# A change to a kernel

A Trainium2 kernel in raw Bass. Each change is traced through the code before it is run; then its result is given, and at the end why.

## The inputs

From the reference program:

~~~python
kernel_name = 'mk_perceiver_d4_seqx_r8_8bc615'
~~~

The reference program's inputs, by name, type and shape:

~~~text
x: float32 [64, 32, 128]
ctx_1024: float32 [64, 257, 128]
mask_BxSxS2_bk1: bool [64, 32, 257]
mask_Bx1xSxS2_bf1: bool [64, 1, 32, 257]
L0_xattn_W_Q: float32 [1024, 128]
L0_xattn_b_Q: float32 [1024]
L0_xattn_W_K: float32 [1024, 128]
L0_xattn_b_K: float32 [1024]
L0_xattn_W_V: float32 [1024, 128]
L0_xattn_b_V: float32 [1024]
L0_xattn_W_out: float32 [128, 1024]
L0_xattn_b_out: float32 [128]
L0_attn_Wq: float32 [128, 1024]
L0_attn_bq: float32 [1024]
L0_attn_Wk: float32 [128, 1024]
L0_attn_bk: float32 [1024]
L0_attn_Wv: float32 [128, 1024]
L0_attn_bv: float32 [1024]
L0_attn_Wo: float32 [1024, 128]
L0_attn_bo: float32 [128]
L0_attn_W1: float32 [128, 512]
L0_attn_b1: float32 [512]
L0_attn_W2: float32 [512, 128]
L0_attn_b2: float32 [128]
L0_attn_g1: float32 [128]
L0_attn_be1: float32 [128]
L0_attn_g2: float32 [128]
L0_attn_be2: float32 [128]
L0_ffn_k0: bool [256, 512]
L0_ffn_k1: bool [512, 512]
L0_ffn_k2: bool [512, 128]
L0_ffn_s0: float32 []
L0_ffn_s1: float32 []
L0_ffn_s2: float32 []
L1_xattn_Wq: float32 [128, 128]
L1_xattn_bq: float32 [128]
L1_xattn_Wk: float32 [128, 128]
L1_xattn_bk: float32 [128]
L1_xattn_Wv: float32 [128, 128]
L1_xattn_bv: float32 [128]
L1_xattn_Wo: float32 [128, 128]
L1_xattn_bo: float32 [128]
L1_attn_norm_w: float32 [128]
L1_attn_norm_b: float32 [128]
L1_attn_qkv_w: float32 [384, 128]
L1_attn_qkv_b: float32 [384]
L1_attn_proj_w: float32 [128, 128]
L1_attn_proj_b: float32 [128]
L1_ffn_Wg: float32 [8, 128, 128]
L1_ffn_Wu: float32 [8, 128, 128]
L1_ffn_Wd: float32 [8, 128, 128]
L1_ffn_Wr: float32 [128, 8]
L1_ffn_temperature: float32 [1]
L2_xattn_Wq: float32 [32, 128]
L2_xattn_bq: float32 [32]
L2_xattn_Wk: float32 [32, 128]
L2_xattn_bk: float32 [32]
L2_xattn_Wv: float32 [128, 128]
L2_xattn_bv: float32 [128]
L2_attn_Wq: float32 [128, 128]
L2_attn_bq: float32 [128]
L2_attn_Wkv_down: float32 [128, 32]
L2_attn_bkv_down: float32 [32]
L2_attn_Wkv_up: float32 [32, 256]
L2_attn_bkv_up: float32 [256]
L2_attn_Wo: float32 [128, 128]
L2_attn_bo: float32 [128]
L2_ffn_Wc: float32 [128, 32, 4]
L2_ffn_bc: float32 [32, 4]
L2_ffn_W1: float32 [32, 4, 128, 32]
L2_ffn_b1: float32 [32, 4, 32]
L2_ffn_W2: float32 [32, 4, 128, 32]
L2_ffn_b2: float32 [32, 4, 128]
L3_xattn_Wq: float32 [128, 128]
L3_xattn_Wk: float32 [128, 8]
L3_xattn_Wv: float32 [128, 8]
L3_xattn_Wp: float32 [128, 128]
L3_xattn_bp: float32 [128]
L3_attn_in_proj_w: float32 [384, 128]
L3_attn_in_proj_b: float32 [384]
L3_attn_out_proj_w: float32 [128, 128]
L3_attn_out_proj_b: float32 [128]
L3_attn_Qp_w: float32 [64, 128]
L3_attn_Qp_b: float32 [64]
L3_attn_Kp_w: float32 [64, 128]
L3_attn_Kp_b: float32 [64]
L3_attn_Vp_w: float32 [128, 128]
L3_attn_Vp_b: float32 [128]
L3_attn_lam: float32 []
L3_attn_ff1_w: float32 [512, 128]
L3_attn_ff1_b: float32 [512]
L3_attn_ff2_w: float32 [128, 512]
L3_attn_ff2_b: float32 [128]
L3_attn_ln1_g: float32 [128]
L3_attn_ln1_b: float32 [128]
L3_attn_ln2_g: float32 [128]
L3_attn_ln2_b: float32 [128]
L3_ffn_gru_w_ih: float32 [3072, 128]
L3_ffn_gru_w_hh: float32 [3072, 1024]
L3_ffn_expr_w: float32 [1024, 128]
L3_ffn_ctx_w: float32 [1024, 128]
L3_ffn_ctx_b: float32 [1024]
L3_ffn_gate_w: float32 [8, 256, 128]
L3_ffn_up_w: float32 [8, 256, 128]
L3_ffn_down_w: float32 [8, 128, 256]
L3_ffn_shared_gate_w: float32 [256, 128]
L3_ffn_shared_up_w: float32 [256, 128]
L3_ffn_shared_down_w: float32 [128, 256]
~~~

## The kernel

This version passes the check below. Parts that the changes do not touch are left out, as marked.

~~~python
from contextlib import ExitStack
import numpy as np
import concourse.bass as bass
from concourse import mybir
F32 = mybir.dt.float32
BF16 = mybir.dt.bfloat16
U8 = mybir.dt.uint8
ALU = mybir.AluOpType
ACT = mybir.ActivationFunctionType
AX = mybir.AxisListType
P = 128
BATCH = 64
# ... lines 13 to 18 left out
R4 = 4 * P
# ... lines 20 to 37 left out
class Signal:
    def __init__(self, prog, name, total, unit=1):
        self.prog, self.name, self.key, self.total, self.unit = prog, name, SHARED.get(name, name), total, unit
        self.sem, self.base = prog.counter(name, total * unit)
        self.count = 0
    def up(self):
        self.count += 1
        return self.sem
    def wait_ge(self, e, n):
        assert n <= self.total, (self.name, n, self.total)
        if n > 0 and self.prog.seen.get((id(e), self.key), 0) < self.base + n * self.unit:
            self.prog.seen[id(e), self.key] = self.base + n * self.unit
            e.wait_ge(self.sem, self.base + n * self.unit)
class Program:
    def __init__(self, nc, ctx, a):
# ... lines 53 to 55 left out
        self.X = self.fixed("X", [P, NTOK])
# ... lines 57 to 60 left out
        self.rstd = self.fixed("rstd", [P, NT])
        self.stats = self.fixed("stats", [P, NT * 6])
        self.moments = self.fixed("moments", [P, NT * 2])
        self.banks = ctx.enter_context(nc.psum_tensor("banks", [P, 8 * 512], F32))
        self.bank = [self.banks[:, 512 * n:512 * n + 512] for n in range(8)]
# ... lines 66 to 81 left out
    def norm_statistics(self, e, layer, q):
# ... lines 83 to 89 left out
        var = self.moments[:, 8 * q:8 * q + 8].rearrange("p (t two) -> p t two", two=2)[:, :, 1]
        e.tensor_scalar(self.rstd[:, 4 * q:4 * q + 4], var, 1e-5, None, ALU.add).then_inc(self.measured.up(), 1)
    def norm_root(self, e, layer, q):
        r = self.rstd[:, 4 * q:4 * q + 4]
        self.measured.wait_ge(e, 4 * layer + q + 1)
        e.activation(r, r, ACT.Sqrt).then_inc(self.rooted.up(), 1)
    def norm_rows(self, e, layer, q):
        r = self.rstd[:, 4 * q:4 * q + 4]
        self.rooted.wait_ge(e, 4 * layer + q + 1)
        e.reciprocal(r, r)
        e.drain()
        for t in range(4 * q, 4 * q + 4):
            e.tensor_scalar(self.y[:, t * P:(t + 1) * P], self.X[:, t * P:(t + 1) * P], self.moments[:, 2 * t:2 * t + 1], self.rstd[:, t:t + 1],
                            ALU.subtract, ALU.mult).then_inc(self.rowed.up(), 1)
# ... lines 104 to 113 left out
class Stage:
    TURN_BANKS = (0, 1, 2, 3)
    def __init__(self, prog, prefix):
        self.prog, self.nc, self.bank, self.index = prog, prog.nc, prog.bank, len(prog.stages)
# ... lines 118 to 123 left out
    def sb(self, name, shape, dt=F32):
        n = size_of(shape, dt)
        at = self.prog.low + self.used if self.left else self.prog.high - self.used - n
        self.used += n
        assert self.used <= self.prog.high - self.prog.low, (name, self.used)
        return self.prog.place(name, shape, dt, at)
# ... lines 130 to 212 left out
class Norm4:
    def __init__(self, stage, times):
        self.stats, self.mv, self.rstd = stage.sb("stats4", [P, 24]), stage.sb("mv4", [P, 8]), stage.sb("rstd4", [P, 4])
        self.var, self.std = stage.sig("norm4_var", times), stage.sig("norm4_std", times)
    def start_dve(self, e, src):
# ... lines 218 to 220 left out
        for u in range(4):
            e.bn_aggr(self.mv[:, 2 * u:2 * u + 2], self.stats[:, u * 6:u * 6 + 6])
        e.drain()
        var = self.mv[:, :].rearrange("p (t two) -> p t two", two=2)[:, :, 1]
        e.tensor_scalar(self.rstd[:, :], var, 1e-5, None, ALU.add).then_inc(self.var.up(), 1)
    def moments_dve(self, e, src, u):
        e.bn_stats(self.stats[:, u * 6:u * 6 + 6], src[:, u * P:(u + 1) * P])
        e.drain()
        e.bn_aggr(self.mv[:, 2 * u:2 * u + 2], self.stats[:, u * 6:u * 6 + 6])
    def variance_dve(self, e):
        var = self.mv[:, :].rearrange("p (t two) -> p t two", two=2)[:, :, 1]
        e.tensor_scalar(self.rstd[:, :], var, 1e-5, None, ALU.add).then_inc(self.var.up(), 1)
    def act(self, e):
        self.var.wait_ge(e, self.std.count + 1)
        e.activation(self.rstd[:, :], self.rstd[:, :], ACT.Sqrt).then_inc(self.std.up(), 1)
# ... lines 236 to 241 left out
    def rows_dve(self, e, src, dst):
        self.std.wait_ge(e, self.var.count)
        e.reciprocal(self.rstd[:, :], self.rstd[:, :])
        e.drain()
        for u in range(4):
            e.tensor_scalar(dst[:, u * P:(u + 1) * P], src[:, u * P:(u + 1) * P], self.mv[:, 2 * u:2 * u + 1],
                            self.rstd[:, u:u + 1], ALU.subtract, ALU.mult)
class SoftmaxCrossAttention(Stage):
# ... lines 250 to 310 left out
    def pe(self, e):
        p, bank = self.prog, self.bank
# ... lines 313 to 315 left out
        for h in range(0, H, 2):
            s = slice(h // 2 * P, h // 2 * P + P)
# ... lines 318 to 375 left out
    def fold(self, e, first, left, right, done, quarters):
        for q in quarters:
            for r in range(4):
                s = slice((4 * q + r) * P, (4 * q + r + 1) * P)
                for half in range(2):
                    rows = slice(64 * half, 64 * half + 64)
# ... lines 382 to 436 left out
        bank = self.bank
# ... lines 438 to 491 left out
        bank = self.bank
# ... lines 493 to 554 left out
    def inverses(self, e, g):
# ... lines 556 to 558 left out
        e.reciprocal(self.rinv[v][:, :], self.rows_sum[v][:, :]).then_inc(self.inverted.up(), 1)
# ... lines 560 to 649 left out
class HeadCrossAttention(Stage):
    X_BANK, T_BANK, AV, RING, PROBS, V_RING = 4, 5, 7, 4, 5, 7
    BIG = 2.0 ** 100
    def __init__(self, prog, prefix, mats, biases, scale, mask=None, masked_to=None):
# ... lines 654 to 705 left out
        p, bank = self.prog, self.bank
# ... lines 707 to 777 left out
    def scores(self, e, g):
# ... lines 779 to 784 left out
        for r in range(4):
            rows = slice(32 * r, 32 * r + 32)
# ... lines 787 to 789 left out
        if masked:
            self.mask_mapped.wait_ge(e, t + 1)
            for r in range(4):
                rows = slice(32 * r, 32 * r + 32)
# ... lines 794 to 812 left out
    def turn_last(self, e, t):
        self.last_taken.wait_ge(e, BPT * (t + 1))
        self.take_x(e, self.diag_ready, t + 1)
        for c in range(4):
            rows = slice(32 * c, 32 * c + 32)
# ... lines 818 to 829 left out
        bank = self.bank
# ... lines 831 to 887 left out
        p, bank = self.prog, self.bank
# ... lines 889 to 968 left out
    def inverses(self, e, g):
# ... lines 970 to 972 left out
        e.reciprocal(self.rinv[v][:, :], self.rows_sum[v][:, :]).then_inc(self.inverted.up(), 1)
# ... lines 974 to 1099 left out
            self.load_context(e, g)
        self.head_made.wait_ge(e, 1)
        self.v_stored.wait_ge(e, 1)
        self.load_values(e, 0)
        for t in range(2, NT):
            self.load_mask(e, t)
            for b in range(BPT):
                self.load_context(e, BPT * t + b)
            self.load_values(e, t - 1)
        self.load_values(e, NT - 1)
    def load_mask(self, e, t):
        if self.mask is None:
            return
        self.mask_mapped.wait_ge(e, t)
        for f in range(4):
            e.dma_start(self.mask_u8[32 * f:32 * f + 32, :].rearrange("q (b s) -> q b s", b=BPT),
                        self.mask[BPT * t:BPT * (t + 1), :, :].rearrange("b q s -> q b s")).then_inc(self.mask_loaded.up(), 16)
    def load_values(self, e, t):
        self.output_done.wait_ge(e, t - 1)
        for r in range(4):
            e.dma_start(self.v_last[t % 2][32 * r:32 * r + BPT * 4, :],
                        self.v_dram[BPT * 4 * t:BPT * 4 * (t + 1), r * P:(r + 1) * P]).then_inc(self.v_loaded[t % 2].up(), 16)
    def load_context(self, e, g):
        n = g % self.RING
        self.kv_mm.wait_ge(e, g - self.RING + 1)
        e.dma_start(self.kvT[n][:, :], self.ctx_T[g]).then_inc(self.kv_loaded[n].up(), 16)
def same_batch(e, t, value):
    e.memset(t[:, :], 0.0)
    e.drain()
    for b in range(BPT):
        e.memset(t[b * SEQ:(b + 1) * SEQ, b * SEQ:(b + 1) * SEQ], value)
class L0Attention(Stage):
    C, DH, ROUNDS = 8, 64, NT // 4
    CHUNK_AT = {2: 0, 3: 1, 4: 2, 5: 3, 6: 4}
    VALUES, TURNS = 2, 3
    def __init__(self, prog, prefix):
        super().__init__(prog, prefix)
        w, sb, sig = self.w, self.sb, self.sig
        self.Wq, self.Wk, self.Wv, self.Wo = (self.rows(n, w[n]) for n in ("Wq", "Wk", "Wv", "Wo"))
        self.W1, self.W2 = self.rows("W1", w["W1"]), self.rows("W2", w["W2"])
        self.bq, self.bk, self.b1 = (self.columns(n, w[n]) for n in ("bq", "bk", "b1"))
        self.g1_col, self.be1_col = self.columns("g1_col", w["g1"]), self.columns("be1_col", w["be1"])
        self.bv, self.bo, self.b2, self.g1, self.be1, self.g2, self.be2 = (
            self.broadcast_row(n, w[n]) for n in ("bv", "bo", "b2", "g1", "be1", "g2", "be2"))
        self.end_of_weights()
        C, DH, N = self.C, self.DH, self.ROUNDS
        self.feat = [[sb("qf", [P, C * R4]), sb("kf", [P, C * R4])] for _ in range(2)]
        self.ex = [sb("ex", [P, R4]) for _ in range(4)]
        self.vext, self.o_tok = ([sb(n, [P, wd]) for _ in range(2)] for n, wd in (("vext", H * (DH + 1)), ("o_tok", H * DH)))
        self.att = [sb("att", [P, 2 * P]) for _ in range(2)]
        self.rec = [sb("rec", [P, H]) for _ in range(2)]
        self.oT = [sb("oT", [P, H * DH]) for _ in range(2)]
        self.s1, self.x1T, self.s2 = (sb(n, [P, R4]) for n in ("s1", "x1T", "s2"))
        self.y_bo = [sb("y_bo", [P, R4]) for _ in range(2)]
        self.hT = sb("hT", [P, 4 * R4])
        self.be1_b2, self.warm = sb("be1_b2", [P, P]), sb("warm", [P, 1])
        self.norm_signals()
        self.norm = Norm4(self, 2 * N)
        self.be1_b2_ready, self.x_offset = sig("be1_b2_ready", 1), sig("x_offset", N)
        self.feature_mm, self.feature_exp, self.key_relu = sig("feature_mm", 16 * N), sig("feature_exp", 16 * N), sig("key_relu", 8 * N)
        self.feature_ready = sig("feature_ready", 16 * N)
        self.value_mm, self.values_ready = sig("value_mm", 8 * N), sig("values_ready", 8 * N)
        self.weight_mm, self.att_ready = sig("weight_mm", 8 * N), sig("att_ready", 8 * N)
        self.apply_mm, self.o_ready = sig("apply_mm", 16 * N), sig("o_ready", 16 * N)
        self.o_turned, self.oT_ready = sig("o_turned", 8 * N), sig("oT_ready", 8 * N)
        self.y_bo_ready = sig("y_bo_ready", N)
        self.onto_mm, self.bo_added, self.s1_ready = sig("onto_mm", 4 * N), sig("attn_bo_added", 4 * N), sig("s1_normed", N)
        self.x1_turned, self.x1T_ready = sig("x1_turned", N), sig("x1T_ready", N)
        self.w1_mm, self.gelu_ready, self.w2_mm, self.s2_ready = sig("w1_mm", 4 * N), sig("mlp_hidden", 4 * N), sig("w2_mm", N), sig("s2_ready", N)
    def pe(self, e):
        self.norm_pe(e, (0, 1, 2))
        self.weights_wait(e)
        for c in range(self.C):
            self.features(e, 0, c)
            if c == 1:
                self.norm_pe(e, (3,))
        for r in range(self.ROUNDS):
            more = r + 1 < self.ROUNDS
            self.values(e, r, 0, 0)
            self.weights(e, r, 0)
# ... lines 1180 to 1189 stand in the diff
                    self.onto_y(e, r, s - 1)
                self.apply(e, r, u)
                if j == 0 and s:
                    self.project(e, r, s - 1, 1)
                if more and u in self.CHUNK_AT:
                    self.features(e, r + 1, self.CHUNK_AT[u])
            if more:
                self.features(e, r + 1, 5)
            self.project(e, r, 3, 0)
            self.project(e, r, 3, 1)
            self.onto_y(e, r, 3)
            if more:
                self.features(e, r + 1, 6)
            self.turn_x1(e, r)
            self.hidden(e, r)
            if more:
                self.features(e, r + 1, 7)
            self.outward(e, r)
    def feature_bank(self, r, c, t):
        return self.bank[t if r or c % 2 == 0 else 4 + t]
    def features(self, e, r, c):
        f = 16 * r + 2 * c
        for t, W in enumerate((self.Wq, self.Wk)):
            self.n_yT.wait_ge(e, r + t + 1 if r == 0 else 4)
            self.feature_ready.wait_ge(e, f + t - (1 if r else 3))
            e.matmul(self.feature_bank(r, c, t)[:, :], W[:, c * P:(c + 1) * P], self.prog.yT[:, r * R4:(r + 1) * R4],
                     start=True, stop=True).then_inc(self.feature_mm.up(), 1)
    def values(self, e, r, s, n):
        self.values_ready.wait_ge(e, 8 * r + 2 * s + n)
        self.x1T_ready.wait_ge(e, r)
        self.n_yT.wait_ge(e, 4)
        e.matmul(self.bank[self.VALUES][:, :], self.prog.yT[:, r * R4 + s * P:r * R4 + (s + 1) * P],
                 self.Wv[:, n * 512:(n + 1) * 512], start=True, stop=True).then_inc(self.value_mm.up(), 1)
    def weights(self, e, r, u):
        s, j = u // 2, u % 2
        self.feature_ready.wait_ge(e, 16 * (r + 1))
        self.att_ready.wait_ge(e, 8 * r + u)
        self.gelu_ready.wait_ge(e, 4 * r)
        qf, kf = self.feat[r % 2]
        for q in range(4):
            for b in range(BPT):
                at = slice((4 * j + q) * R4 + s * P + b * SEQ, (4 * j + q) * R4 + s * P + (b + 1) * SEQ)
                for odd in range(2):
                    lo = odd * self.DH
                    i = e.matmul(self.bank[4 + odd][b * SEQ:(b + 1) * SEQ, q * SEQ:(q + 1) * SEQ], kf[lo:lo + self.DH, at], qf[lo:lo + self.DH, at],
                                 start=True, stop=True, tile_position=(lo, b * SEQ))
        i.then_inc(self.weight_mm.up(), 1)
    def apply(self, e, r, u):
        s, j, z = u // 2, u % 2, (u // 2) % 2
        self.values_ready.wait_ge(e, 8 * r + 2 * s + 2)
        self.gelu_ready.wait_ge(e, 4 * r)
        self.att_ready.wait_ge(e, 8 * r + u + 1)
        for odd in range(2):
            self.o_ready.wait_ge(e, 16 * r + 2 * u - 2 + odd + 1)
            for q in range(4):
                h = 8 * j + 2 * q + odd
                for b in range(BPT):
                    own = slice(b * SEQ, (b + 1) * SEQ)
                    i = e.matmul(self.bank[6 + odd][own, q * 65:(q + 1) * 65], self.att[u % 2][own, odd * P + q * SEQ:odd * P + (q + 1) * SEQ],
                                 self.vext[z][own, h * 65:(h + 1) * 65], start=True, stop=True, tile_position=(b * SEQ, b * SEQ))
            i.then_inc(self.apply_mm.up(), 1)
    def turns_bank(self, s, n):
        return self.bank[self.VALUES if (s, n) == (3, 1) else self.TURNS]
    def project(self, e, r, s, n):
        self.o_ready.wait_ge(e, 16 * r + 4 * s + 4)
        self.bo_added.wait_ge(e, 4 * r + s)
        self.s2_ready.wait_ge(e, r)
        self.n_yT.wait_ge(e, 4)
        if (s, n) == (3, 1):
            self.values_ready.wait_ge(e, 8 * r + 8)
        else:
            self.oT_ready.wait_ge(e, 8 * r + 2 * s + n)
        for q in range(4):
# ... lines 1263 to 1270 stand in the diff
        self.s1_ready.wait_ge(e, r + 1)
        self.oT_ready.wait_ge(e, 8 * r + 8)
        for s in range(4):
            i = e.transpose(self.bank[self.VALUES][:, s * P:(s + 1) * P], self.s1[:, s * P:(s + 1) * P], self.prog.ident[:, :])
        i.then_inc(self.x1_turned.up(), 1)
    def hidden(self, e, r):
        self.x1T_ready.wait_ge(e, r + 1)
        self.att_ready.wait_ge(e, 8 * r + 8)
        self.o_ready.wait_ge(e, 16 * r + 16)
        for c in range(4):
            e.matmul(self.bank[4 + c][:, :], self.W1[:, c * P:(c + 1) * P], self.x1T[:, :], start=True, stop=True).then_inc(self.w1_mm.up(), 1)
    def outward(self, e, r):
        self.gelu_ready.wait_ge(e, 4 * r + 4)
        self.bo_added.wait_ge(e, 4 * r + 4)
        for s in range(4):
            for c in range(4):
                i = e.matmul(self.bank[self.TURNS][:, s * P:(s + 1) * P], self.hT[:, c * R4 + s * P:c * R4 + (s + 1) * P],
                             self.W2[:, c * P:(c + 1) * P], start=c == 0, stop=c == 3)
        i.then_inc(self.w2_mm.up(), 1)
    def act(self, e):
        self.norm_act_yT(e, (0, 1))
        self.norm_act_std(e)
        self.norm_act_yT(e, (2,))
        self.weights_wait(e)
        for c in range(self.C):
            self.exp_features(e, 0, c)
            if c == 1:
                self.norm_act_yT(e, (3,))
        for r in range(self.ROUNDS):
            more = r + 1 < self.ROUNDS
            for u in range(8):
                if u % 2 == 0 and u:
                    self.take_turned(e, r, u // 2 - 1, 0)
                    if r and u == 2:
                        self.norm.act(e)
                    self.take_turned(e, r, u // 2 - 1, 1)
                if more and u in self.CHUNK_AT:
                    self.exp_features(e, r + 1, self.CHUNK_AT[u])
            if more:
                self.exp_feature(e, r + 1, 5, 0)
                self.exp_feature(e, r + 1, 5, 1)
            self.take_turned(e, r, 3, 0)
            if more:
                self.relu_key(e, r + 1, 5)
            self.take_turned(e, r, 3, 1)
            self.load_table(e, ACT.Sqrt)
            self.norm.act(e)
            if more:
                self.exp_feature(e, r + 1, 6, 0)
            else:
                for q in range(3):
                    self.next_root(e, q)
            self.x1_turned.wait_ge(e, r + 1)
            self.w1_mm.wait_ge(e, 4 * r)
            e.activation(self.x1T[:, :], self.bank[self.VALUES][:, :], ACT.Identity, bias=self.be1_col[:, 0:1],
                         scale=self.g1_col[:, 0:1]).then_inc(self.x1T_ready.up(), 1)
            if more:
                self.exp_feature(e, r + 1, 6, 1)
                self.relu_key(e, r + 1, 6)
            self.load_table(e, ACT.Gelu)
            self.w2_mm.wait_ge(e, r)
            for k in range(4):
                self.w1_mm.wait_ge(e, 4 * r + k + 1)
                e.activation(self.hT[:, k * R4:(k + 1) * R4], self.bank[4 + k][:, :], ACT.Gelu,
                             bias=self.b1[:, k:k + 1]).then_inc(self.gelu_ready.up(), 1)
            if more:
                self.exp_features(e, r + 1, 7)
        self.norm.act(e)
    def take_turned(self, e, r, s, n):
        self.o_turned.wait_ge(e, 8 * r + 2 * s + n + 1)
        self.onto_mm.wait_ge(e, 4 * r + s - 1)
        e.copy(self.oT[s % 2][:, n * 512:(n + 1) * 512], self.turns_bank(s, n)[:, :]).then_inc(self.oT_ready.up(), 1)
    def load_table(self, e, function):
        e.activation(self.warm[:, :], self.prog.ones[:, 0:1], function)
    def exp_features(self, e, r, c):
        self.exp_feature(e, r, c, 0)
        self.exp_feature(e, r, c, 1)
        self.relu_key(e, r, c)
    def exp_feature(self, e, r, c, t):
        f, b = 16 * r + 2 * c + t, (self.bq, self.bk)[t]
        self.feature_mm.wait_ge(e, f + 1)
        self.feature_ready.wait_ge(e, f - 3)
        e.activation(self.ex[2 * (c % 2) + t][:, :], self.feature_bank(r, c, t)[:, :], ACT.Exp, bias=b[:, c:c + 1]).then_inc(self.feature_exp.up(), 1)
    def relu_key(self, e, r, c):
        self.feature_exp.wait_ge(e, 16 * r + 2 * c + 2)
        bank = self.feature_bank(r, c, 1)
        e.activation(bank[:, :], bank[:, :], ACT.Relu, bias=self.bk[:, c:c + 1]).then_inc(self.key_relu.up(), 1)
    def dve(self, e):
        self.norm_dve(e)
        for t in self.vext:
            e.memset(t[:, :].rearrange("p (h j) -> p h j", h=H)[:, :, self.DH:], 1.0)
        e.drain()
        self.weights_wait(e)
        for c in range(self.C):
            self.make_features(e, 0, c)
        for r in range(self.ROUNDS):
            more = r + 1 < self.ROUNDS
            self.add_values(e, r, 0, 0)
            self.within_batch(e, r, 0)
            self.add_values(e, r, 0, 1)
            for u in range(8):
                s, j = u // 2, u % 2
                if u < 7:
                    self.within_batch(e, r, u + 1)
                if more and u - 1 in self.CHUNK_AT:
                    self.make_features(e, r + 1, self.CHUNK_AT[u - 1])
                if s < 3:
                    self.add_values(e, r, s + 1, j)
                if j == 1 and s:
                    self.add_y(e, r, s - 1)
                self.over_sums(e, r, u)
                if r:
                    self.second_norm(e, r - 1, u)
            if more:
                self.make_features(e, r + 1, 5)
            self.add_y(e, r, 3)
            self.norm.variance_dve(e)
            self.norm.rows_dve(e, self.s1, self.s1)
            e.drain().then_inc(self.s1_ready.up(), 1)
            if more:
                self.make_features(e, r + 1, 6)
            else:
                for q in range(3):
                    self.next_rows(e, q)
            self.x1_turned.wait_ge(e, r + 1)
            e.tensor_tensor(four(self.s1), four(self.s1), row4(self.g1), ALU.mult)
            e.drain()
            self.be1_b2_ready.wait_ge(e, 1)
            e.tensor_tensor(four(self.s1), four(self.s1), row4(self.be1_b2), ALU.add)
            e.drain()
            if more:
                self.make_features(e, r + 1, 7)
# ... lines 1403 to 1410 stand in the diff
            self.norm.start_dve(e, self.s2)
        if part == 2:
            self.norm.rows_dve(e, self.s2, self.s2)
        if part == 3:
            e.tensor_tensor(four(self.s2), four(self.s2), row4(self.g2), ALU.mult)
        if part == 4:
            self.x_offset.wait_ge(e, r + 1)
            e.tensor_tensor(x, x, self.s2[:, :], ALU.add)
        if part == 5 and r < 3:
            self.next_statistics(e, r)
        e.drain()
    def make_features(self, e, r, c):
        for t in range(2):
            f, bank = 16 * r + 2 * c + t, self.feature_bank(r, c, t)
            self.weight_mm.wait_ge(e, 8 * (r - 1))
            self.feature_exp.wait_ge(e, f + 1)
            if t == 0:
                e.tensor_scalar(bank[:, :], bank[:, :], self.bq[:, c:c + 1], 0.0, ALU.add, ALU.max)
                e.drain()
            else:
                self.key_relu.wait_ge(e, 8 * r + c + 1)
            e.scalar_tensor_tensor(self.feat[r % 2][t][:, c * R4:(c + 1) * R4], self.ex[2 * (c % 2) + t][:, :], 1.0, bank[:, :],
                                   ALU.min, ALU.add).then_inc(self.feature_ready.up(), 1)
    def add_values(self, e, r, s, n):
        self.value_mm.wait_ge(e, 8 * r + 2 * s + n + 1)
        self.apply_mm.wait_ge(e, 16 * r + 4 * (s - 1))
        e.tensor_tensor(self.vext[s % 2][:, :].rearrange("p (h j) -> p h j", h=H)[:, 8 * n:8 * n + 8, 0:self.DH],
                        self.bank[self.VALUES][:, :].rearrange("p (h j) -> p h j", h=8),
                        self.bv[:, n * 512:(n + 1) * 512].rearrange("p (h j) -> p h j", h=8), ALU.add).then_inc(self.values_ready.up(), 1)
    def within_batch(self, e, r, u):
        self.weight_mm.wait_ge(e, 8 * r + u + 1)
        self.apply_mm.wait_ge(e, 16 * r + 2 * (u - 1))
        e.tensor_copy(self.att[u % 2][:, :].rearrange("p (o q) -> p o q", o=2),
                      self.prog.banks[:, 4 * 512:6 * 512].rearrange("p (o q) -> p o q", o=2)[:, :, 0:P]).then_inc(self.att_ready.up(), 1)
    def over_sums(self, e, r, u):
        s, j, z = u // 2, u % 2, (u // 2) % 2
        views = [self.bank[6 + odd][:, 0:4 * 65].rearrange("p (h j) -> p h j", h=4) for odd in range(2)]
        at = lambda odd: slice(4 * (2 * j + odd), 4 * (2 * j + odd) + 4)
        rec = self.rec[z]
        for odd in range(2):
            self.apply_mm.wait_ge(e, 16 * r + 2 * u + odd + 1)
            e.tensor_scalar(rec[:, at(odd)], views[odd][:, :, self.DH], 1e-6, None, ALU.add)
        e.drain()
        e.reciprocal(rec[:, 8 * j:8 * j + 8], rec[:, 8 * j:8 * j + 8])
        e.drain()
        self.o_turned.wait_ge(e, 8 * r + 2 * (s - 1))
        for odd in range(2):
            e.tensor_tensor(self.o_tok[z][:, :].rearrange("p (j r o d) -> p j o r d", j=2, r=4, o=2)[:, j, odd], views[odd][:, :, 0:self.DH],
                            rec[:, at(odd)].unsqueeze(2).to_broadcast([P, 4, self.DH]), ALU.mult).then_inc(self.o_ready.up(), 1)
    def add_y(self, e, r, s):
        at = slice(s * P, (s + 1) * P)
        self.y_bo_ready.wait_ge(e, r + 1)
        self.onto_mm.wait_ge(e, 4 * r + s + 1)
        e.tensor_tensor(self.s1[:, at], self.bank[self.TURNS][:, 0:P], self.y_bo[r % 2][:, at], ALU.add).then_inc(self.bo_added.up(), 1)
        e.drain()
        self.norm.moments_dve(e, self.s1, s)
        e.drain()
    def pool(self, e):
        p = self.prog
        self.weights_wait(e)
        e.tensor_tensor(self.be1_b2[:, :], self.be1[:, :], self.b2[:, :], ALU.add).then_inc(self.be1_b2_ready.up(), 1)
        p.rowed.wait_ge(e, NT * (self.index + 1))
        for r in range(self.ROUNDS):
            at = slice(r * R4, (r + 1) * R4)
            self.bo_added.wait_ge(e, 4 * (r - 1))
            e.tensor_tensor(four(self.y_bo[r % 2]), p.y[:, at].rearrange("p (t d) -> p t d", d=P), row4(self.bo),
                            ALU.add).then_inc(self.y_bo_ready.up(), 1)
            x = p.X[:, at].rearrange("p (t d) -> p t d", d=P)
            e.tensor_tensor(x, x, row4(self.be2), ALU.add).then_inc(self.x_offset.up(), 1)
class L0Ffn(Stage):
    FC, ROUNDS, TURN_BANKS, PARTS = 4, NT // 4, (0, 1, 2, 7), 3
    def __init__(self, prog, prefix):
        super().__init__(prog, prefix)
        w, N, FC = self.w, self.ROUNDS, self.FC
        self.raw = [self.rows(f"k{n}", w[f"k{n}"], U8) for n in range(3)]
        self.scales = self.sb("scales", [P, 3])
        for n in range(3):
            self.more(self.scales[:, n:n + 1], w[f"s{n}"].partition_broadcast(P))
        self.end_of_weights()
        self.W = [self.sb(f"W{n}", [P, c * wd], dt) for n, c, wd, dt in ((0, 2, 512, BF16), (1, 4, 512, BF16), (2, 4, 128, F32))]
# ... lines 1491 to 1501 left out
    def split(self, e, x, rest, low):
        e.tensor_tensor(rest, x, self.high(x), ALU.subtract)
        e.drain()
        return e.tensor_tensor(low, rest, self.high(rest), ALU.subtract)
# ... lines 1506 to 1522 left out
    def first(self, e, r):
        self.signs_ready.wait_ge(e, 1)
        self.y_split.wait_ge(e, r + 1)
        at = slice(r * R4, (r + 1) * R4)
        parts = self.parts(self.prog.yT[:, at], self.y_rest[r % 2][:, :], self.y_low[r % 2][:, :])
        for c in range(self.FC):
            self.n_yT.wait_ge(e, max(r, c % 2) + 1)
            self.relu0.wait_ge(e, self.FC * r + c - 1)
            for n, part in enumerate(parts):
                i = e.matmul(self.bank[c % 2][:, :], self.W[0][:, c * P:(c + 1) * P], part, start=n == 0, stop=n == 2)
            i.then_inc(self.mm0.up(), 1)
    def second(self, e, r):
        FC = self.FC
# ... lines 1536 to 1539 left out
        for c in range(FC):
            self.relu1.wait_ge(e, FC * r + c - 1)
            for k in range(FC):
                self.h_split.wait_ge(e, FC * r + k + 1)
                for n, part in enumerate(self.parts(of(h0, k), of(self.h_rest, k), of(self.h_low, k))):
                    i = e.matmul(self.bank[2 + c % 2][:, :], self.W[1][:, k * 512 + c * P:k * 512 + (c + 1) * P], part,
# ... lines 1546 to 1590 left out
    def split_hidden(self, e, r):
        FC = self.FC
        self.mm1.wait_ge(e, FC * (r - 1))
        for c in range(FC):
            at = slice(c * R4, (c + 1) * R4)
            self.relu0.wait_ge(e, FC * r + c + 1)
            self.split(e, self.h[r % 2][0][:, at], self.h_rest[r % 2][:, at], self.h_low[r % 2][:, at]).then_inc(self.h_split.up(), 1)
# ... lines 1598 to 1604 left out
    def dve(self, e):
# ... lines 1606 to 1608 left out
        e.tensor_tensor(self.W[0][:, 0:512], self.W[0][:, 0:512], self.W[0][:, 512:1024], ALU.subtract).then_inc(self.signs_ready.up(), 1)
# ... lines 1610 to 1630 left out
class L1Attention(Stage):
    GROUPS = NT // 4
    def __init__(self, prog, prefix):
# ... lines 1634 to 1650 left out
        self.attended, self.oT_ready = sig("attended", N), sig("oT_ready", N)
        self.output_done, self.x_offset, self.x_done = sig("output_done", N), sig("x_offset", N), sig("x_done", N)
    def pe(self, e):
        p, bank, N = self.prog, self.bank, self.GROUPS
# ... lines 1655 to 1660 left out
        for step in range(N + 4):
            g = step - 4
            if 0 <= g < N:
                self.oT_ready.wait_ge(e, g + 1)
# ... lines 1665 to 1669 left out
            if 0 <= g < N:
                self.att_ready.wait_ge(e, g + 1)
                self.v_ready.wait_ge(e, g + 1)
                self.oT_ready.wait_ge(e, g)
# ... lines 1674 to 1702 left out
    def act(self, e):
# ... lines 1704 to 1708 left out
        for step in range(N + 4):
            g = step - 3
            if 0 <= g < N:
                self.attended.wait_ge(e, g + 1)
                self.output_done.wait_ge(e, g - 1)
                e.copy(self.oT[g % 2][:, :], self.bank[5][:, :]).then_inc(self.oT_ready.up(), 1)
# ... lines 1715 to 1728 left out
    def tiles_again(self, n):
        return slice(12 * n, 12 + 4 * n)
# ... lines 1731 to 1734 left out
    def again_dve(self, e, n):
        p, at = self.prog, self.tiles_again(n)
        r, rstd = self.again[:, at], p.rstd[:, at]
        var = p.moments[:, 2 * at.start:2 * at.stop].rearrange("p (t two) -> p t two", two=2)[:, :, 1]
        e.tensor_tensor(r, rstd, rstd, ALU.mult)
        e.drain()
        e.tensor_tensor(r, r, var, ALU.mult)
        e.drain()
        e.tensor_scalar(r, r, 1e-5, None, ALU.add).then_inc(self.again_var.up(), 1)
    def again_inverse(self, e, n):
        r = self.again[:, self.tiles_again(n)]
        self.again_std.wait_ge(e, n + 1)
        e.reciprocal(r, r).then_inc(self.again_ready.up(), 1)
    def dve(self, e):
# ... lines 1749 to 1762 left out
        for step in range(N + 4):
            g = step - 4
            if 0 <= g < N:
                self.output_done.wait_ge(e, g + 1)
                x = p.X[:, g * R4:(g + 1) * R4]
                self.x_offset.wait_ge(e, g + 1)
# ... lines 1769 to 1784 left out
    def pool(self, e):
# ... lines 1786 to 1791 left out
        for g in range(self.GROUPS):
# ... lines 1793 to 1797 left out
            e.tensor_tensor(x, x, y_bp[:, :], ALU.add).then_inc(self.x_offset.up(), 1)
# ... lines 1799 to 1805 left out
class L1Ffn(Stage):
    E, I = 8, 128
# ... lines 1808 to 1827 left out
        bank, E, yT = self.bank, self.E, self.prog.yT
# ... lines 1829 to 1876 left out
    def dve(self, e):
        E = self.E
        self.weights_wait(e)
        e.reciprocal(self.temp[:, :], self.temp[:, :]).then_inc(self.temp_ready.up(), 1)
# ... lines 1881 to 1884 left out
        def TS(o, a, s1, s2, p1, p2=None):
            if p2 is None:
                e.tensor_scalar(A[o], A[a], s1, s2, p1)
            else:
                e.tensor_scalar(A[o], A[a], s1, s2, p1, p2)
# ... lines 1890 to 1899 left out
        def RC(o):
            e.reciprocal(A[o], A[o])
# ... lines 1902 to 1906 left out
        e.tensor_scalar(A["dist"], A["inh"], center, None, ALU.subtract).then_inc(self.dist_ready.up(), 1)
# ... lines 1908 to 1932 left out
        TT("fb", "fb", "wz", ALU.subtract)
# ... lines 1934 to 1952 left out
        r, x, X = n // self.E, n % self.E, self.prog.X
# ... lines 1954 to 1994 left out
        p, bank = self.prog, self.bank
# ... lines 1996 to 2101 left out
        bank, scale = self.bank, self.DQ ** -0.5
# ... lines 2103 to 2173 left out
class TurnedHeads:
    def __init__(self, stage, jobs, turn_banks, out_banks, scale, buffers, rows):
        sb, sig = stage.sb, stage.sig
        self.bank, self.turn_banks, self.out_banks, self.scale, self.ident = stage.bank, turn_banks, out_banks, scale, stage.prog.ident
# ... lines 2178 to 2196 left out
    def make_weights(self, e, weights):
# ... lines 2198 to 2200 left out
        for m in range(4):
            e.tensor_copy(own[:, m * P:(m + 1) * P].rearrange("p (g m j) -> p m g j", g=4, m=4)[:, m],
                          weights.rearrange("p (g m j) -> p m g j", g=4, m=4)[:, m])
# ... lines 2204 to 2216 left out
        bank, s = self.bank[self.turn_banks[j % len(self.turn_banks)]], self.s[j % len(self.s)]
# ... lines 2218 to 2227 left out
        bank, pT = self.bank[self.out_banks[j % len(self.out_banks)]], self.pT[j % 2]
# ... lines 2229 to 2238 left out
    def out_dve(self, e, j, out):
        bank, sm = self.bank[self.out_banks[j % len(self.out_banks)]], self.sum[j % 2]
        self.applied.wait_ge(e, j + 1)
        e.reciprocal(sm[:, :], bank[:, P:2 * P])
        e.drain()
        e.tensor_tensor(out, bank[:, 0:P], sm[:, :], ALU.mult).then_inc(self.out_ready.up(), 1)
class LatentHeads(TurnedHeads):
# ... lines 2246 to 2277 left out
        bank, kh = self.bank[self.score_banks[j % 2]], self.kh[j % 2]
# ... lines 2279 to 2285 left out
    def softmax_dve(self, e, j):
        hb = lambda t: t[:, :].rearrange("p (h q) -> p h q", h=H)
        z, bank = j % 2, self.bank[self.score_banks[j % 2]]
# ... lines 2289 to 2294 left out
        e.tensor_tensor(hb(self.s[z]), hb(bank), self.mx[z][:, :].unsqueeze(2).to_broadcast([P, H, SEQ]),
                        ALU.subtract).then_inc(self.s_ready.up(), 1)
# ... lines 2297 to 2300 left out
class L2Attention(Stage):
    DL, RING, PHASES, TURN = 32, 8, 12, 7.5
    def __init__(self, prog, prefix):
# ... lines 2304 to 2330 left out
        (self.q_mm, self.lat_ready, self.q_rot, self.q_ready, self.kv_mm, self.k_rot, self.k_ready, self.ga_ready, self.gate_mm,
         self.gate_ready, self.oT_ready, self.out_mm, self.bo_added, self.x_added) = (
# ... lines 2333 to 2340 left out
    def pe(self, e):
        p, bank, attn = self.prog, self.bank, self.attn
# ... lines 2343 to 2348 left out
        for t, phase, r in self.each((self.TURN, 10, 8, 5, 2, 7, 0)):
# ... lines 2350 to 2383 left out
            if phase == 10:
                self.oT_ready.wait_ge(e, t + 1)
# ... lines 2386 to 2409 left out
    def dve(self, e):
        p, bank, attn = self.prog, self.bank, self.attn
# ... lines 2412 to 2430 left out
        for t, phase, r in self.each((11, 10, 9, 6, 5, 4, 8, 3, 1)):
# ... lines 2432 to 2465 left out
            if phase == 10:
                self.out_mm.wait_ge(e, back)
                e.scalar_tensor_tensor(self.oT[r][:, :], self.gate[r][:, :], 0.5 * 0.2, self.o[r][:, :], ALU.mult, ALU.add).then_inc(self.oT_ready.up(), 1)
# ... lines 2469 to 2483 left out
        attn, X = self.attn, self.prog.X
# ... lines 2485 to 2502 left out
class RowTiledHeads(TurnedHeads):
# ... lines 2504 to 2506 left out
        self.banks = stage.prog.banks
# ... lines 2508 to 2523 left out
    def mask_keys(self, e, r, kT):
        self.scored.wait_ge(e, r)
        for t in range(2):
            x = slice(8 * t, 8 * t + 8)
# ... lines 2528 to 2531 left out
    def scores_pe(self, e, r, qT):
        self.kh_made.wait_ge(e, r + 1)
        self.pT_ready.wait_ge(e, 4 * r)
        for x in range(4 * BPT):
            s, b = x // BPT, x % BPT
            for g in range(4):
                rows = slice(32 * g, 32 * g + 32)
# ... lines 2539 to 2541 left out
    def softmax_dve(self, e, j):
# ... lines 2543 to 2549 left out
        e.tensor_tensor(self.s[n][:, :].rearrange("p (g m k) -> p g m k", g=4, k=SEQ), of_tile,
                        by_group(self.mx[n]).unsqueeze(3).to_broadcast([P, 4, 4, SEQ]), ALU.subtract).then_inc(self.s_ready.up(), 1)
class L3Attention(Stage):
    R, TOP, ROUNDS, W34 = 64, 6, NT // 4, SEQ + 2
    TURN_BANKS = (4, 5, 6, 0)
    OWN_BANKS, V_BANK, X_BANK, HIDDEN, W2_BANK, SPARSE, DENSE, SPARSE_SCORES = (4, 6), 5, 4, (5, 4), 5, 4, 5, 7
    def __init__(self, prog, prefix):
        super().__init__(prog, prefix)
        w, sb, sig, R, N = self.w, self.sb, self.sig, self.R, self.ROUNDS
# ... lines 2559 to 2565 left out
        self.b_out, self.b_f2, self.lam, self.g1, self.be1, self.g2, self.be2 = (
            self.broadcast_row(n, w[s]) for n, s in (("b_out", "out_proj_b"), ("b_f2", "ff2_b"), ("lam", "lam"), ("g1", "ln1_g"),
                                                     ("be1", "ln1_b"), ("g2", "ln2_g"), ("be2", "ln2_b")))
# ... lines 2569 to 2572 left out
        self.norm = Norm4(self, 2 * N)
        self.V2, self.oT, self.s1, self.x1T = (sb(n, [P, R4]) for n in ("V2", "oT", "s1", "x1T"))
        self.s2, self.y_bo = ([sb(n, [P, R4]) for _ in range(2)] for n in ("s2", "y_bo"))
# ... lines 2576 to 2589 left out
    def pe(self, e):
        p, attn, N = self.prog, self.attn, self.ROUNDS
# ... lines 2592 to 2629 left out
    def project(self, e, r, first):
        R = self.R
# ... lines 2632 to 2658 left out
    def turn_x1(self, e, m):
        self.s2_normed.wait_ge(e, m + 1)
        self.own_ready.wait_ge(e, min(4 * m + 8, 4 * self.ROUNDS))
        self.V_ready.wait_ge(e, min(m + 2, self.ROUNDS))
        for s in range(4):
            i = e.transpose(self.bank[self.X_BANK][:, s * P:(s + 1) * P], self.s2[m % 2][:, s * P:(s + 1) * P], self.prog.ident[:, :])
# ... lines 2665 to 2677 left out
    def sparse_output(self, e, r):
        self.spT_ready.wait_ge(e, r + 1)
        self.V_ready.wait_ge(e, r + 1)
        for s in range(4):
            at = slice(s * P, (s + 1) * P)
            i = e.matmul(self.bank[self.SPARSE][:, at], self.spT[:, at], self.V2[:, at], start=True, stop=True)
        i.then_inc(self.sparse_out.up(), 1)
    def dense_output(self, e, r):
        self.s2_ready.wait_ge(e, r)
        for s in range(4):
            at = slice(s * P, (s + 1) * P)
            self.attn.out_ready.wait_ge(e, 4 * r + s + 1)
            i = e.matmul(self.bank[self.DENSE][:, at], self.oT[:, at], self.outT[:, :], start=True, stop=True)
        i.then_inc(self.dense_out.up(), 1)
    def act(self, e):
        bank, attn, N = self.bank, self.attn, self.ROUNDS
# ... lines 2694 to 2701 left out
        for r in range(N + 1):
# ... lines 2703 to 2706 left out
            if m >= 0:
                self.norm.act(e)
# ... lines 2709 to 2727 left out
            if r < N:
                for s in range(4):
                    attn.softmax_act(e, 4 * r + s)
                for s in (0, 2):
                    attn.turn_act(e, 4 * r + s)
                    attn.turn_act(e, 4 * r + s + 1)
                    if s and m >= 0:
                        self.norm.act(e)
                    if r + 1 < N:
                        self.take_projections(e, r + 1, s)
        self.norm.act(e)
# ... lines 2739 to 2754 left out
    def dve(self, e):
        p, bank, attn, N = self.prog, self.bank, self.attn, self.ROUNDS
# ... lines 2757 to 2768 left out
        for r in range(N + 1):
            m = r - 1
            if m >= 0:
                self.norm.start_dve(e, self.s1)
                self.norm.rows_dve(e, self.s1, self.s2[m % 2])
# ... lines 2774 to 2792 left out
            if m >= 0:
                s2 = self.s2[m % 2]
                self.w2_mm.wait_ge(e, m + 1)
                e.tensor_tensor(s2[:, :], bank[self.W2_BANK][:, :], s2[:, :], ALU.add).then_inc(self.s2_ready.up(), 1)
                e.drain()
                self.norm.start_dve(e, s2)
# ... lines 2799 to 2801 left out
            if m >= 0:
                self.norm.rows_dve(e, s2, s2)
# ... lines 2804 to 2817 left out
    def scale_rows(self, e, m, gain, offset):
        s2 = self.s2[m % 2]
        e.tensor_tensor(four(s2), four(s2), row4(gain), ALU.mult)
        e.drain()
        e.tensor_tensor(four(s2), four(s2), row4(offset), ALU.add)
        e.drain()
    def add_x(self, e, m):
        x = self.prog.X[:, m * R4:(m + 1) * R4]
        self.scale_rows(e, m, self.g2, self.be2)
        e.tensor_tensor(x, x, self.s2[m % 2][:, :], ALU.add)
# ... lines 2828 to 2837 left out
    def sparse_max(self, e, r):
# ... lines 2839 to 2843 left out
        e.tensor_tensor(A3, S3, self.amx[:, :].unsqueeze(2).to_broadcast([P, 4, SEQ]), ALU.subtract).then_inc(self.sparse_sub.up(), 1)
    def sparse_top(self, e, r):
# ... lines 2846 to 2850 left out
        e.reciprocal(self.asm[:, :], self.asm[:, :])
# ... lines 2852 to 2860 left out
    def sparse_rest(self, e, r):
        A3, R3 = (t[:, :].rearrange("p (s k) -> p s k", s=4)[:, :, 0:SEQ] for t in (self.aw, self.rest))
        P3 = self.sp_[:, :].rearrange("p (s k) -> p s k", s=4)
        e.tensor_tensor(P3, A3, R3, ALU.subtract)
# ... lines 2865 to 2869 left out
        e.reciprocal(self.asm[:, :], self.asm[:, :])
# ... lines 2871 to 2877 left out
    def pool(self, e):
# ... lines 2879 to 2887 left out
        for r in range(self.ROUNDS):
# ... lines 2889 to 2894 left out
class L2Ffn(Stage):
# ... lines 2896 to 2921 left out
    def staggered(self, count, phases, last):
        for step in range(count + last):
            for phase in phases:
                n = step - phase
                if 0 <= n < count:
                    yield n, phase
    def pe(self, e):
        p, bank = self.prog, self.bank
        self.norm_pe(e, (0, 1, 2))
        self.weights_wait(e)
        for g, phase in self.staggered(4, (2, 1, 0), 2):
# ... lines 2933 to 2945 left out
            if phase == 2:
# ... lines 2947 to 2950 left out
                for s in range(4):
                    for b in range(BPT):
                        lo, at = b * SEQ, slice(s * P, (s + 1) * P)
                        i = e.matmul(bank[2 + b][:, at], p.y[lo:lo + SEQ, g * R4 + s * P:g * R4 + (s + 1) * P],
                                     self.pick_tok[g % 2][lo:lo + SEQ, at], start=True, stop=True)
# ... lines 2956 to 2992 left out
    def expert_pe(self, e, n):
# ... lines 2994 to 2996 left out
        for k in range(2):
            x = 2 * n + k
            for s in range(self.SETS):
                rows = slice(32 * s, 32 * s + 32)
# ... lines 3001 to 3003 left out
    def act(self, e):
        bank = self.bank
# ... lines 3006 to 3019 left out
        for n in range(self.PAIRS):
            self.inner_mm.wait_ge(e, n + 1)
            self.expert_mm.wait_ge(e, n - 3)
            for k in range(2):
                at = slice(k * BATCH, (k + 1) * BATCH)
                i = e.activation(self.inner[n % 4][:, at], bank[n % 2][:, at], ACT.Relu, bias=self.b1[:, 2 * n + k:2 * n + k + 1])
# ... lines 3026 to 3036 left out
        bank, X = self.bank, self.prog.X
# ... lines 3038 to 3069 left out
class L3Ffn(Stage):
    E, F, HID, HALF, Q, GROUP = 8, 256, 8 * P, 512, 256, 8
    BANK_R, BANK_HN, BANK_XN, BANK_ZA, BANK_ZB, BANK_TA, BANK_TB, BANK_GR = range(8)
# ... lines 3073 to 3117 left out
        S = SEQ
# ... lines 3119 to 3161 left out
        p, bank, E = self.prog, self.bank, self.E
# ... lines 3163 to 3188 left out
    def product(self, e, b, gate, kc, cols, start, stop, i):
        n = cols.stop - cols.start
        for hf in range(2):
# ... lines 3192 to 3194 left out
            else:
                at = ((kc % 4) * 2 + kc // 4) * BATCH
                lhs, rhs = self.hT[:, at:at + BATCH], self.W[gate][:, kc, hf * self.HALF + cols.start:hf * self.HALF + cols.stop]
# ... lines 3198 to 3208 left out
    def step_pe(self, e, i):
        every, cA, cB = slice(0, self.HALF), slice(0, self.Q), slice(self.Q, self.HALF)
        R, HN, XN, ZA, ZB = range(5)
# ... lines 3212 to 3237 left out
    def gram_pe(self, e, i):
        if i % self.GROUP == 2 and i > self.GROUP or i == SEQ:
            self.own_ready.wait_ge(e, self.own_mm.count + 1)
            e.matmul(self.bank[self.BANK_TB][:, self.Q:], self.same[:, :], self.own[:, :], start=True, stop=True).then_inc(self.own_mm.up(), 1)
    def routing_pe(self, e, slot):
        TA, GR, HALF = self.bank[self.BANK_TA], self.bank[self.BANK_GR], self.HALF
# ... lines 3244 to 3258 left out
        p, bank, E, Q = self.prog, self.bank, self.E, self.Q
# ... lines 3260 to 3290 left out
    def root(self, e, src):
        self.gram_sum.wait_ge(e, self.gram_root.count + 1)
# ... lines 3293 to 3320 left out
    def dve(self, e):
        p, bank, E, HALF, Q = self.prog, self.bank, self.E, self.HALF, self.Q
# ... lines 3323 to 3329 left out
        for half in range(2):
            s = slice(half * Q, (half + 1) * Q)
# ... lines 3332 to 3334 left out
        for i in range(SEQ):
# ... lines 3336 to 3346 left out
            e.tensor_tensor(d_[:, :], hb[:, :], n_[:, :], ALU.subtract)
# ... lines 3348 to 3350 left out
            for half in range(2):
                s = slice(half * Q, (half + 1) * Q)
# ... lines 3353 to 3370 left out
    def inverse(self, e):
        e.tensor_scalar(self.inv[:, :], self.inv[:, :], 1e-12, None, ALU.max)
        e.drain()
        e.reciprocal(self.inv[:, :], self.inv[:, :])
# ... lines 3375 to 3384 left out
    def gram_deviation(self, e, g):
# ... lines 3386 to 3389 left out
        e.tensor_tensor(wide(self.dev), wide(self.dev), self.expert(4 * self.GROUP), ALU.subtract)
# ... lines 3391 to 3413 left out
    def routing_dve(self, e, slot):
        groups = lambda t: t.rearrange("p (c d) -> p c d", c=4)
        at, E, GR = slice(4 * slot, 4 * slot + 4), self.E, self.bank[self.BANK_GR]
# ... lines 3417 to 3419 left out
        e.tensor_reduce(self.s_num[:, at], groups(self.pr[:, :]), AX.X, ALU.add)
        self.sq_ready.wait_ge(e, 2 * slot + 1)
        e.tensor_reduce(self.s_expr[:, at], groups(self.sq[:, :]), AX.X, ALU.add).then_inc(self.expr_summed.up(), 1)
# ... lines 3423 to 3425 left out
        e.tensor_reduce(self.s_state[:, at], groups(self.sq[:, :]), AX.X, ALU.add).then_inc(self.expr_summed.up(), 1)
# ... lines 3427 to 3461 left out
    def tail_dve(self, e):
        E, bank = self.E, self.bank
# ... lines 3464 to 3467 left out
        def TS(o, a, s1, s2, p1, p2=None):
            if p2 is None:
                e.tensor_scalar(A[o], A[a], s1, s2, p1)
            else:
                e.tensor_scalar(A[o], A[a], s1, s2, p1, p2)
# ... lines 3473 to 3482 left out
        def RC(o):
            e.reciprocal(A[o], A[o])
# ... lines 3485 to 3525 left out
        e.tensor_tensor(A["second"], A["second"], A["first"], ALU.subtract).then_inc(self.share_exp.up(), 1)
# ... lines 3527 to 3545 left out
        (r, x), down, share, X = self.TILES[n], self.bank[4 + n % 2], self.nm["pick"], self.prog.X
# ... lines 3547 to 3667 left out
def perceiver(nc, a, out):
    with ExitStack() as ctx:
        ctx.enter_context(nc.allow_non_contiguous_dma(reason="bias columns and head-major weights are small"))
        prog = Program(nc, ctx, a)
        make_stages(prog, out)
        stages, closed = prog.stages, prog.closed
        for s, after in zip(stages, stages[1:]):
# ... lines 3675 to 3716 left out
        for s in prog.signals:
            assert s.count == s.total or s is closed, (s.name, s.count, s.total)
# ... lines 3719 to 3733 left out
~~~

## The check

Each version is built for the chip and then run in the instruction-level simulator with its race detector on. The run must end, and the outputs must be finite and agree with the reference within bounds. A version can fail by a data race, a semaphore race, a deadlock, NaN or inf, wrong values, a read of memory that it has not written, or a refusal by the build. The simulator fills memory that was never written with NaN and refuses most reads of bytes that still belong to an earlier tile.

## Change 1, to the kernel above

~~~diff
--- before.py
+++ after.py
@@ -1180,10 +1180,10 @@
             self.values(e, r, 0, 1)
             for u in range(8):
                 s, j = u // 2, u % 2
+                if u < 7:
+                    self.weights(e, r, u + 1)
                 if j == 0 and s:
                     self.project(e, r, s - 1, 0)
-                if u < 7:
-                    self.weights(e, r, u + 1)
                 if s < 3:
                     self.values(e, r, s + 1, j)
                 if j == 1 and s:
@@ -1263,8 +1263,9 @@
             i = e.transpose(self.turns_bank(s, n)[:, q * P:(q + 1) * P], self.o_tok[s % 2][:, (4 * n + q) * P:(4 * n + q + 1) * P], self.prog.ident[:, :])
         i.then_inc(self.o_turned.up(), 1)
     def onto_y(self, e, r, s):
-        self.oT_ready.wait_ge(e, 8 * r + 2 * s + 2)
         for c in range(8):
+            if c % 4 == 0:
+                self.oT_ready.wait_ge(e, 8 * r + 2 * s + c // 4 + 1)
             i = e.matmul(self.bank[self.TURNS][:, 0:P], self.oT[s % 2][:, c * P:(c + 1) * P], self.Wo[:, c * P:(c + 1) * P], start=c == 0, stop=c == 7)
         i.then_inc(self.onto_mm.up(), 1)
     def turn_x1(self, e, r):
@@ -1403,8 +1404,20 @@
             self.w2_mm.wait_ge(e, r + 1)
             e.tensor_tensor(self.s2[:, :], self.bank[self.TURNS][:, :], self.s1[:, :], ALU.add).then_inc(self.s2_ready.up(), 1)
             e.drain()
-        for part in range(6):
-            self.second_norm(e, self.ROUNDS - 1, part)
+        self.second_norm(e, self.ROUNDS - 1, 1)
+        self.last_add(e)
+    def last_add(self, e):
+        norm, at = self.norm, lambda u: slice(u * P, (u + 1) * P)
+        x = self.prog.X[:, (self.ROUNDS - 1) * R4:self.ROUNDS * R4]
+        for u in range(4):
+            e.scalar_tensor_tensor(self.s2[:, at(u)], self.s2[:, at(u)], norm.mv[:, 2 * u:2 * u + 1], self.g2[:, :], ALU.subtract, ALU.mult)
+        norm.std.wait_ge(e, norm.var.count)
+        e.reciprocal(norm.rstd[:, :], norm.rstd[:, :])
+        self.x_offset.wait_ge(e, self.ROUNDS)
+        e.drain()
+        for u in range(4):
+            e.scalar_tensor_tensor(x[:, at(u)], self.s2[:, at(u)], norm.rstd[:, u:u + 1], x[:, at(u)], ALU.mult, ALU.add)
+        e.drain()
     def second_norm(self, e, r, part):
         x = self.prog.X[:, r * R4:(r + 1) * R4]
         if part == 1:
~~~

### Trace

1. The hunks in order.
- PE loop of `L0Attention`: `weights(e, r, u + 1)` moves ahead of `project(e, r, s - 1, 0)`. It touches banks 4 and 5, bank 3, `weight_mm`, `att_ready` and `o_ready`.
- `onto_y`: one wait for `oT_ready >= 8r+2s+2` becomes two, 8r+2s+1 before c=0 and 8r+2s+2 before c=4. It touches bank 3 columns 0:128 and `oT[s % 2]`.
- DVE tail: six `second_norm` parts for round 3 become part 1 plus `last_add`.
- New `last_add`: touches `s2`, `norm.mv`, `norm.rstd`, `g2`, the last 512 columns of `X`, `norm.std` and `x_offset`.

2. Can the moved `weights` hang? At PE u it waits for `att_ready >= 8r+u+1`, which is `within_batch(u)`. DVE issues that at its iteration u-1, after the work of iteration u-2. It waits for `weight_mm >= 8r+u+1` and `apply_mm >= 16r+2(u-1)`. The latter is apply(u-2), issued by PE two iterations earlier. For u=2, `within_batch(2)` needs weights(2), issued at PE u=1, and apply(0). DVE iteration 0 needs apply(0) for `over_sums`. Middle trip u=5: DVE iteration 3 holds `add_y(0)`, which needs `onto_y(0)`, issued at PE u=3. Last trip u=6 issues weights(7) and needs `within_batch(6)`; DVE iteration 4 needs apply(4). Nothing waits on the later project. No cycle arises.

3. Does the moved `weights` overwrite live data? Banks 4 and 5 hold weights(u) until `within_batch(u)` copies them. `self.att_ready.wait_ge(e, 8 * r + u)` inside `weights`, called with u+1, closes that. `project` keeps its own waits.

4. Which bank do the transposes before `onto_y` use? `turns_bank` returns VALUES (bank 2) only for `(s, n) == (3, 1)`, otherwise TURNS (bank 3). For s=0 both project(0,0) and project(0,1) therefore write all 512 columns of bank 3. project(0,1) waits for `oT_ready >= 8r+1`, so the first half has been copied by then. It ends with `o_turned` = 8r+2.

ACT's reader is `take_turned(e, r, 0, 1)`. It waits for `o_turned >= 8r+2`, then runs `e.copy(self.oT[s % 2][:, n * 512:(n + 1) * 512], self.turns_bank(s, n)[:, :])`. That reads all of bank 3 and raises `oT_ready` to 8r+2.

5. Does the first half of `onto_y(0)` wait for that read? At c=0 the wait is `oT_ready >= 8r + 0 + 0 + 1`, which PE already waited for in project(0,1); `seen` even suppresses a repeated wait. The matmul then writes bank 3 columns 0:128 with `start=True`. The wait for 8r+2 comes only at c=4, after four writes. Within `onto_y`, nothing orders the ACT read of project(0,1) before these writes.

6. Could another PE wait between project(0,1) and `onto_y(0)` order it? Take r=0.
- After project(0,1) at u=2 comes `features(1, 0)`. With f=16 it waits for `feature_ready` of 15 and 16. Those come from round 0 features, made before the round loop.
- At u=3, weights(4) waits for `att_ready >= 4`. DVE raises that in `within_batch(3)` at its u=2.
- values(2,1) waits for `values_ready >= 5`. That is `add_values(2,0)`, also at DVE u=2.
- DVE first depends on ACT work after `take_turned(0,1)` in `make_features(1, 0)`. That runs at its u=3, since u-1=2, and so comes after both increments.
- `over_sums` at DVE u=2 follows those increments too, and its `o_turned` wait is a PE counter.
No route carries ACT's copy of project(0,1) to PE before c=0. The suspicion stands.

7. Middle trip s=1, `onto_y(1)` at u=5. The c=0 wait is `oT_ready >= 8r+3`, again already met before project(1,1). values(3,1) waits for `values_ready >= 8r+7`, raised by `add_values(3,0)` at DVE u=4. DVE has by then seen `make_features(r+1, 1)`, whose ACT exponentials were issued at ACT u=3. `take_turned(1, 1)` is at ACT u=4, so it is still unordered. s=2 has the same bank pattern.
For s=3, project(3,1) goes to bank 2. `oT_ready >= 8r+7` proves the bank 3 copy finished, so the split is sound there only.

8. What does the chip do? PE writes bank 3 while ACT reads it, in the same quadrants. The Trainium skill's PSUM page says a TensorE write beside a ScalarE access of one bank and quadrant raises a collision, and that PSUM must be guarded by bank and quadrant. Besides the collision, ACT's columns 0:128 may already hold the partial product rather than transposed rows. In-order PE issue gives no help against another engine.

9. Operand side of `onto_y`: c=0..3 read `oT` columns 0:512, written by `take_turned(s, 0)`, and 8r+2s+1 covers them. c=4..7 read the second half after 8r+2s+2. The largest count is 24+6+2=32=8N. Only the output bank is unprotected.

10. `last_add`, values: part 1 runs `start_dve` on `s2`, then the closing drain. `mv` and the statistics reads of `s2` are therefore finished. The first four operations make (s2-mean)*g2. The final four make that times rstd plus x, the same algebra as parts 2 to 4. `be2` is already in x by `x_offset >= 4`, which equals ROUNDS.

11. `last_add`, ordering: `norm.std.wait_ge(e, norm.var.count)` precedes the reciprocal, and ACT's closing `self.norm.act(e)` supplies the root. The drain separates both `s2` and `rstd` writes from their readers. The scalars are [P,1] and the tensors [P,128] in SBUF. The in-place x addresses coincide element for element. Part 5 was inactive for r=3, and part 0 had no printed work except its drain. This hunk closes.

12. Weighing: the reorder and `last_add` hold. The early half of `onto_y` leaves PE writes to bank 3 unordered against ACT's read of the second transposed half, first at r=0, s=0. Wrong values could follow on some timings, but the missing order is present on every schedule and the race detector should meet it first. The forecast is a data race.

Verdict before the run: it fails with a data race (chance of passing: 3 in 100).

### Result

The version failed with a data race.

~~~text
PsumBankConflict: PSUM bank conflict (core 0): PE WRITE(banks) and the earlier Activation READ(banks) both use PSUM bank 3, partitions 0-31, and nothing orders them: the earlier instruction is Activation instruction #571 and engine PE is only synchronized with Activation instructions through #570.
Prior Instruction I-20644 : ACT TensorCopy wait:S[o_turned]>=2 out=[dt.float32@oT_107_155_set+512:[[1024, 128], [1, 512]]] in=[dt.float32@banks_set+1536:[[4096, 128], [1, 512]]]  update:S[oT_ready]++1
Current Instruction I-3821 :  PE Matmult out=[dt.float32@banks_set+1536:[[4096, 128], [1, 128]]] in=[dt.float32@Wo_76_124_set:[[1024, 128], [1, 128]], dt.float32@oT_107_155_set:[[1024, 128], [1, 128]]] start_tensor_calc=True stop_tensor_calc=False tile_size=(128, 128) tile_position=(0, 0) 
~~~

## Trying a fix

Steps 5 to 7 found it: the PE Matmult into bank 3 from 1536, width 128, is c=0 of `onto_y(0)`, and Activation #571 is the copy that waits for `o_turned` 2. Synchronization through #570 stops one short. A repair can require both copies for s below 3; the split stays for s=3.

~~~diff
--- before.py
+++ after.py
@@ -1266,5 +1266,5 @@
         for c in range(8):
             if c % 4 == 0:
-                self.oT_ready.wait_ge(e, 8 * r + 2 * s + c // 4 + 1)
+                self.oT_ready.wait_ge(e, 8 * r + 2 * s + (c // 4 + 1 if s == 3 else 2))
             i = e.matmul(self.bank[self.TURNS][:, 0:P], self.oT[s % 2][:, c * P:(c + 1) * P], self.Wo[:, c * P:(c + 1) * P], start=c == 0, stop=c == 7)
         i.then_inc(self.onto_mm.up(), 1)
~~~

For s=0..2, c=0 now waits for 8r+2s+2, so both ACT reads of bank 3 precede the first write. For s=3, 8r+7 covers the only bank 3 copy, 8r+8 covers the second operand half, and the other copy reads bank 2. No count or space changes, and the awaited copies need no later PE work. The remaining risk is a hidden fault in the moved `weights` or `last_add`; both trace clean, so a pass is likely. Chance of passing: 93 in 100.

The patched version passed the check.

The pass confirms that the added order removes the reported conflict; no chip ran the patched version. It cures the fault, restoring the order for `s` 0 to 2, and gives up the early half of `onto_y` there, so the overlap with the second copy remains for `s == 3` alone. The moved `weights` and `last_add` passed in the same version, but no run tested either alone.

## Why change 1 failed

The deciding rule is the message's bank conflict: a TensorE write and a ScalarE read of one PSUM bank and quadrant need an order between them, even where the matmul's operands are ready. The Trainium skill's PSUM page agrees; by it a chip could raise a collision error and read wrong data where the two overlap. If the matmul ran first, the copy would take overwritten columns (not run). Before the change, the wait for `8 * r + 2 * s + 2` ahead of c=0 protected these lines.

The trace in hindsight. The forecast was right. Step 5 decided it by setting the c=0 wait against ACT's read, and step 6 ruled out a detour through DVE.

In step 2 the sentence "Nothing waits on the later project" is false: `take_turned` and `over_sums` both wait on `o_turned`. The no-cycle finding stands, because the `over_sums(4)` that precedes `within_batch(6)` on DVE needs only 8r+2, from `project(0, 1)` at PE u=2. The route through ACT asks for no more: `make_features(r + 1, 1)` at DVE u=4 needs the exponentials of ACT u=3, which come after `take_turned(0, 1)` and before `take_turned(1, 0)`.

The patched version's pass supports the moved `weights`, `last_add` and the s=3 split together, in the check and not on a chip.

To carry over. When a PE wait is split so that a matmul starts on part of its operands, check also what the dropped half of the wait protected in the output bank. Here the operand in `oT` was ready, but nothing ordered ACT's read of bank 3 before the matmul's write.
